# A change to a kernel

A Trainium2 kernel in raw Bass. Each change is traced through the code before it is run; then its result is given, and at the end why.

## The inputs

From the reference program:

~~~python
kernel_name = 'mk_gnn_ffn_d1_gnn_r8_44c12b'
~~~

The reference program's inputs, by name, type and shape:

~~~text
x: float32 [6250, 256]
src: int32 [106250]
dst: int32 [106250]
edge_type_400: int32 [106250]
L0_gnn_rel1: float32 [400, 256]
L0_gnn_W_in1: float32 [256, 256]
L0_gnn_W_out1: float32 [256, 256]
L0_gnn_W_loop1: float32 [256, 256]
L0_gnn_b1: float32 [256]
L0_gnn_rel2: float32 [400, 256]
L0_gnn_W_in2: float32 [256, 256]
L0_gnn_W_out2: float32 [256, 256]
L0_gnn_W_loop2: float32 [256, 256]
L0_gnn_b2: float32 [256]
L0_gnn_res: float32 [1]
L0_gnn_mu_w: float32 [256, 256]
L0_gnn_mu_b: float32 [256]
L0_ffn_Wr: float32 [256, 8]
L0_ffn_br: float32 [8]
L0_ffn_W1: float32 [8, 256, 512]
L0_ffn_b1: float32 [8, 512]
L0_ffn_W2: float32 [8, 512, 256]
L0_ffn_b2: float32 [8, 256]
L0_ffn_gamma: float32 [256]
L0_ffn_beta: float32 [256]
~~~

## The kernel

This version passes the check below. Parts that the changes do not touch are left out, as marked.

~~~python
from contextlib import ExitStack
import concourse.bass as bass
from concourse import mybir
ALU = mybir.AluOpType
# ... lines 5 to 11 stand in the diff
ds = bass.ds
P = 128
NODES, DIM = 6250, 256
DC = DIM // P
CHUNK = 2 * P
CHUNKS = -(-NODES // CHUNK)
NODES_PAD = CHUNKS * CHUNK
EDGES = 106250
HALF = EDGES // 2
GROUP = 4
RING = 16
GROUPS_IN_RING = RING // GROUP
TILES_HALF = -(-HALF // (P * RING)) * RING
TILES = 2 * TILES_HALF
GROUPS = TILES // GROUP
STEPS = TILES // RING
WIN = 64
HOT_ACT = 2
WINDOWS = -(-NODES // WIN)
ACC_W = NODES_PAD
# ... lines 32 to 40 stand in the diff
assert 0 < REST and 2 * REST <= P
HID = 512
HC = HID // P
EXPERTS = 8
# ... lines 45 to 49 left out
def wait_past(eng, sem, value):
    if not isinstance(value, int) or value > 0:
        eng.wait_ge(sem, value)
def wait_apart(eng, sem, value, passed):
    if not isinstance(value, int) or value > 0:
        eng.wait_ge(sem, value)
        eng.sem_inc(passed, 1)
# ... lines 57 to 74 left out
class Scope:
# ... lines 76 to 82 left out
    def sb(self, name, shape, dt=F32):
        return self.ctx.enter_context(self.nc.sbuf_tensor(f"{self.name}_{name}", shape, dt))
    def ps(self, name, shape, dt=F32):
        return self.ctx.enter_context(self.nc.psum_tensor(f"{self.name}_{name}", shape, dt))
    def sem(self, name):
        self.sems.append(self.nc.alloc_semaphore(f"{self.name}_{name}"))
        return self.sems[-1]
def rows_of(dram, c):
    return dram[ds(c * CHUNK, CHUNK), :].rearrange("(j p) d -> p j d", p=P)
def product(pe, out, a, b, first=True, last=True):
# ... lines 93 to 105 stand in the diff
        gmin = group_max[:, 0]
        gmax = group_max[:, 1]
        half_at = s.sb("half_at", [P, GROUPS])
        acc_at = s.sb("acc_at", [P, GROUPS])
        span = s.sb("span", [P, GROUPS])
# ... lines 111 to 115 left out
        mv = s.sb("mv", [P, BUFS, 2, 2])
        rstd = s.sb("rstd", [P, BUFS, 2])
# ... lines 118 to 125 stand in the diff
        zeroed = s.sem("zeroed")
        chain = s.sem("chain")
# ... lines 128 to 136 left out
        passed = s.sem("passed")
        block = ctx.enter_context(nc.Block())
# ... lines 139 to 145 stand in the diff
                wait_past(sp, emb_done, c + 1 - BUFS)
                sp.dma_start(x_rows[:, b], rows_of(x, c)).then_inc(x_in[b], 16)
            def store(c, b, n):
                sp.wait_ge(emb_done, c + 1)
                sp.dma_start(rows_of(emb, c), e_rows[:, b]).then_inc(stored[b], 16)
                sp.wait_ge(copied, c + 1)
                sp.dma_start(emb_t[ds(c, 1)].rearrange("o p f -> p (o f)"),
                             e_t[:, b].rearrange("p k n -> p (k n)")).then_inc(stored[b], 16)
# ... lines 154 to 160 stand in the diff
        def _(pool):
            pool.memset(K["ident"][:], 0.0).then_inc(consts, 1)
            pool.memset(K["ones_r"][:].bitcast(F32), 1.0).then_inc(consts, 1)
            pool.iota(K["type_of"][:], [[P, RCHUNKS]], base=0, channel_multiplier=1,
                      allow_small_or_imprecise_dtypes=True).then_inc(consts, 1)
            pool.memset(K["minus_half"][:], -0.5).then_inc(consts, 1)
            pool.memset(K["eps"][:], EPS).then_inc(consts, 1)
            pool.memset(K["zeros"][:], 0.0).then_inc(consts, 1)
            pool.iota(K["node_iota"][:], [[1, WIN]], base=0, channel_multiplier=0,
                      allow_small_or_imprecise_dtypes=True).then_inc(consts, 1)
            pool.iota(half_at[:], [[ACC_W, 2], [0, GROUPS // 2]], base=0, channel_multiplier=0,
                      allow_small_or_imprecise_dtypes=True).then_inc(consts, 1)
# ... lines 173 to 179 stand in the diff
            def inverse_deviation(c, b, n):
                pool.wait_ge(mv_done, 2 * c + 2)
                wait_past(pool, emb_done, c + 1 - BUFS)
                pool.tensor_tensor(rstd[:, b], mv[:, b, :, 1], K["eps"][:], ALU.add).then_inc(rstd_done, 1)
                pool.wait_ge(rstd_done, 2 * c + 1)
                pool.tensor_tensor(rstd[:, b], rstd[:, b], K["minus_half"][:, 0:2], ALU.pow).then_inc(rstd_done, 1)
            over_chunks(pool, (0, inverse_deviation), ring=BUFS)
        @block.vector
        def _(dve):
# ... lines 189 to 200 stand in the diff
            def moments(c, b, n):
                dve.wait_ge(x_in[b], 16 * (n + 1))
# ... lines 203 to 205 left out
                for j in range(2):
                    wait_apart(dve, stats_done, 2 * c + 1 + j, passed)
                    dve.bn_aggr(mv[:, b, j], stats[:, b, j]).then_inc(mv_done, 1)
            def normalize(c, b, n):
# ... lines 210 to 212 left out
                for j in range(2):
                    ins = dve.tensor_scalar(e_rows[:, b, j], x_rows[:, b, j], mv[:, b, j, 0:1],
                                            rstd[:, b, j:j + 1], ALU.subtract, ALU.mult)
                ins.then_inc(emb_done, 1)
            over_chunks(dve, (0, moments), (1, normalize), ring=BUFS)
            dve.wait_ge(reduced, 1)
            dve.wait_ge(consts, 9)
            dve.tensor_tensor(span[:], gmax, gmin, ALU.add).then_inc(chain, 1)
            dve.tensor_tensor(K["dst_rel"][:].rearrange("p (g t) -> p g t", t=GROUP),
                              K["dst"][:].rearrange("p (g t) -> p g t", t=GROUP),
                              gmin.unsqueeze(2).to_broadcast([P, GROUPS, GROUP]), ALU.add).then_inc(chain, 1)
# ... lines 224 to 238 stand in the diff
            def transpose(c, b, n):
                pe.wait_ge(emb_done, c + 1)
                wait_past(pe, copied, c + 1 - BUFS)
                for k in range(DC):
                    for j in range(2):
                        ins = pe.transpose(tr[b][:, k, j * P:(j + 1) * P],
                                           e_rows[:, b, j, k * P:(k + 1) * P], K["ident"][:])
                ins.then_inc(tr_done, 1)
            over_chunks(pe, (0, transpose), ring=BUFS)
        @block.scalar
        def _(act):
            def copy(c, b, n):
                act.wait_ge(tr_done, c + 1)
                wait_past(act, stored[b], 32 * n)
                act.copy(e_t[:, b], tr[b][:]).then_inc(copied, 1)
            def clear(c, b, n):
# ... lines 255 to 263 stand in the diff
    def turn(i, q):
        for lag, stage in stages:
            step = i + (q - lag) // GROUPS_IN_RING
            g = GROUPS_IN_RING * i + q - lag
            if not isinstance(g, int) or 0 <= g < GROUPS:
                stage(g, (q - lag) % GROUPS_IN_RING, step)
    apart = 2 if rolled else STEPS
    for i in range(apart):
        for q in range(GROUPS_IN_RING):
            turn(i, q)
    if rolled:
        with eng.Fori(apart, STEPS) as i:
            for q in range(GROUPS_IN_RING):
# ... lines 277 to 289 stand in the diff
        m_hi = s.sb("m_hi", [P, 2, GROUP, DIM + 2], F32R)
        m_lo = s.sb("m_lo", [P, 2, GROUP, DIM], F32R)
        sel = s.sb("sel", [P, GROUPS_IN_RING, (GROUP + 1) * WIN], F32R)
        sums_sb = s.sb("sums_sb", [WIN, 2, DIM + 2])
# ... lines 294 to 305 stand in the diff
        hot_act = s.sem("hot_act")
        rel_done = s.sem("rel_done")
        selected = s.sem("selected")
        messages = s.sem("messages")
        hi_done = s.sem("hi_done")
        lo_done = s.sem("lo_done")
        filled = s.sem("filled")
        summed = s.sem("summed")
        sums_copied = s.sem("sums_copied")
        turned = s.sem("turned")
        acc_added = s.sem("acc_added")
        deg_added = s.sem("deg_added")
        win_step = s.sem("win_step")
        win_selected = s.sem("win_selected")
        win_summed = s.sem("win_summed")
        win_added = s.sem("win_added")
# ... lines 322 to 344 stand in the diff
                                            bass.IndirectOffsetOnAxis(ap=at, axis=0)).then_inc(gathered[q], 16)
            over_groups(pool, (0, gather))
        @block.scalar
        def _(act):
            act.dma_start(rel_sb[:, 0:FULL, :], rel[0:FULL * P, :].rearrange("(c p) d -> p c d", p=P))\
               .then_inc(rel_in, 16)
            act.wait_ge(rel_zero, 1)
            for at in (0, 32):
                act.dma_start(rel_sb[at:at + REST, FULL, :], rel[FULL * P:RELS, :]).then_inc(rel_in, 16)
# ... lines 354 to 365 stand in the diff
                    ins = act.activation(hot[:, q % 2, c], hot[:, q % 2, c].bitcast(F32), ACT.Relu,
                                         bias=1.0, scale=-1.0)
                ins.then_inc(hot_act, 1)
            def copy_sums(g, q, i):
                act.wait_ge(summed, g + 1)
                wait_past(act, turned, g - 1)
# ... lines 372 to 380 stand in the diff
            dve.memset(sel[:].bitcast(F32), 0.0).then_inc(filled, 1)
            dve.memset(m_hi[:, :, :, DIM:].bitcast(F32), 0.0).then_inc(filled, 1)
            dve.wait_ge(filled, 2)
            dve.memset(m_hi[:, :, :, DIM:DIM + 1].bitcast(F32), 1.0).then_inc(filled, 1)
# ... lines 385 to 387 left out
            dve.tensor_tensor(rel_lo[:], rel_sb[:, 0:FULL, :], rel_hi[:, 0:FULL, :].bitcast(F32),
                              ALU.subtract).then_inc(rel_split, 1)
# ... lines 390 to 411 stand in the diff
                                         dst.unsqueeze(2).to_broadcast([P, GROUP, WIN]), ALU.is_equal)
            def add(b, base, acc_at, added, counted):
                part = K["acc"][:, ds(acc_at, WIN), :]
                dve.tensor_tensor(part, part, sums_t[b][:, 0:DC, :].rearrange("p k n -> p n k"),
                                  ALU.add).then_inc(added, 1)
                if first:
                    part = K["deg"][:, ds(base, WIN)]
                    dve.tensor_tensor(part, part, sums_t[b][:, DC, :], ALU.add).then_inc(counted, 1)
            def short():
                def one_window(g, q, i):
                    wait_past(dve, summed, g + 1 - GROUPS_IN_RING)
                    select(sel[:, q, 0:GROUP * WIN].rearrange("p (t n) -> p t n", n=WIN),
                           K["dst_rel"][:, ds(GROUP * g, GROUP)]).then_inc(selected, 1)
                def add_window(g, q, i):
                    base = dve.value_load(K["base"][0:1, ds(g, 1)], min_val=0, max_val=ACC_W - WIN) if first else None
                    acc_at = dve.value_load(K["acc_at"][0:1, ds(g, 1)], min_val=0, max_val=2 * ACC_W - WIN)
                    dve.wait_ge(turned, g + 1)
                    wait_past(dve, acc_added, g)
# ... lines 430 to 440 stand in the diff
                    with dve.Fori(0, WINDOWS) as w:
                        dve.wait_ge(win_step, g * (2 * WINDOWS + 1) + 2 * w + 1)
                        dve.tensor_scalar(win_base[:], win_base[:], float(WIN), None, ALU.add).then_inc(win_step, 1)
                        dve.wait_ge(win_step, g * (2 * WINDOWS + 1) + 2 * w + 2)
                        dve.tensor_scalar(shifted[:], K["dst"][:, ds(GROUP * g, GROUP)], win_base[:, 0:1], None,
                                          ALU.subtract).then_inc(win_step, 1)
                        dve.wait_ge(win_step, g * (2 * WINDOWS + 1) + 2 * w + 3)
# ... lines 448 to 454 stand in the diff
                short()
            with dve.Else():
                long()
        @block.tensor
# ... lines 459 to 468 stand in the diff
                            ins = pe.matmul(rg[q % 2][:, t, :], hot[:, q % 2, c, t * P:(t + 1) * P], part[:, c, :],
                                            start=(c == 0 and part is rel_hi), stop=(c == FULL))
                ins.then_inc(rel_done, 1)
            def short():
                def one_window(g, q, i):
                    pe.wait_ge(selected, g + 1)
                    pe.wait_ge(lo_done, g + 1)
                    wait_past(pe, sums_copied, g - 1)
                    for t in range(GROUP):
                        lhs = sel[:, q, t * WIN:t * WIN + P]
                        pe.matmul(sums[q % 2][:], lhs, m_hi[:, q % 2, t, :], start=(t == 0), stop=False)
                        ins = pe.matmul(sums[q % 2][:, 0:DIM], lhs, m_lo[:, q % 2, t, :], start=False,
                                        stop=(t == GROUP - 1))
                    ins.then_inc(summed, 1)
                def turn_over(g, q, i):
                    pe.wait_ge(sums_copied, g + 1)
                    if first:
                        wait_past(pe, deg_added, g - 1)
                    wait_apart(pe, acc_added, g - 1, passed)
                    for k in range(DC):
                        ins = pe.transpose(sums_t[q % 2][:, k, :], sums_sb[:, q % 2, k * P:(k + 1) * P],
                                           K["ident"][0:WIN, 0:WIN])
                    if first:
                        ins = pe.transpose(sums_t[q % 2][:, DC, :],
# ... lines 493 to 499 stand in the diff
                        for part in (m_hi, m_lo):
                            for t in range(GROUP):
                                ins = pe.matmul(sums_t[0][:, k, :], part[:, q % 2, t, k * P:(k + 1) * P],
                                                sel[:, q, t * WIN:(t + 1) * WIN], start=(part is m_hi and t == 0),
                                                stop=(part is m_lo and t == GROUP - 1))
                    if first:
                        for t in range(GROUP):
                            ins = pe.matmul(sums_t[0][:, DC, :], K["ones_r"][:], sel[:, q, t * WIN:(t + 1) * WIN],
                                            start=(t == 0), stop=(t == GROUP - 1))
                    return ins
                def all_windows(g, q, i):
                    wait_apart(pe, lo_done, g + 1, passed)
                    with pe.Fori(0, WINDOWS) as w:
                        pe.wait_ge(win_selected, g * WINDOWS + w + 1)
                        pe.wait_ge(win_added, g * WINDOWS + w + 1)
                        if first:
                            pe.wait_ge(win_deg, g * WINDOWS + w + 1)
# ... lines 517 to 523 stand in the diff
            with pe.Else():
                long()
def phase_dense(nc, K, layer, prev_t, next_t, next_rows, W_in, W_out, W_loop, b, tail=None):
    first = layer == 0
    with ExitStack() as ctx:
        s = Scope(nc, ctx, f"dense{layer}")
        n_mat = 3 if first else 4
# ... lines 531 to 585 left out
        passed = s.sem("passed")
        act_passed = s.sem("act_passed")
        sp_passed = s.sem("sp_passed")
        def sums(h, c):
# ... lines 590 to 596 left out
        block = ctx.enter_context(nc.Block())
# ... lines 598 to 603 left out
        def _(sp):
# ... lines 605 to 610 left out
            if not first:
                sp.dma_start(mub_sb[:], mu_b.partition_broadcast(P)).then_inc(w_in, 16)
                sp.dma_start(K["wr"][:], Wr.rearrange("(c p) e -> p c e", p=P)).then_inc(route_in, 16)
                sp.dma_start(K["br"][:], br.partition_broadcast(P)).then_inc(route_in, 16)
            def load(c, b, n, d, m):
                wait_past(sp, h_done, c + 1 - DEEP)
                sp.dma_start(prev[:, d].rearrange("p k n -> p (k n)"),
                             prev_t[ds(c, 1)].rearrange("o p f -> p (o f)")).then_inc(prev_in[d], 16)
# ... lines 619 to 640 left out
            for k in range(2):
                times = (CHUNKS + 1 - k) // 2
                sp.wait_ge(rows_out[k], 16 * times)
                sp.wait_ge(t_out[k] if first else x2_out[k], 16 * times)
        @block.gpsimd
        def _(pool):
# ... lines 647 to 657 left out
            def add_bias(c, b, n, d, m):
                pool.wait_ge(x_in[b], 16 * (n + 1))
                pool.tensor_tensor(xb[:, b], xb[:, b], mub_sb[:].unsqueeze(1).to_broadcast([P, 2, DIM]),
                                   ALU.add).then_inc(xb_done, 1)
            def inverse_deviation(c, b, n, d, m):
                pool.wait_ge(mv_done, 2 * c + 2)
                wait_past(pool, rows_done, c - 1)
                pool.tensor_tensor(rstd[:, b], mv[:, b, :, 1], K["eps"][:], ALU.add).then_inc(rstd_done, 1)
# ... lines 666 to 679 left out
        def _(dve):
# ... lines 681 to 696 left out
                dve.scalar_tensor_tensor(h_t[:, b], h_t[:, b], K["res"][:, 0:1], prev[:, d], ALU.mult,
                                         ALU.add).then_inc(h_done, 1)
# ... lines 699 to 708 left out
            def normalize(c, b, n, d, m):
# ... lines 710 to 712 left out
                for j in range(2):
                    ins = dve.tensor_scalar(rows[:, b, j], x2[:, b, j], mv[:, b, j, 0:1], rstd[:, b, j:j + 1],
# ... lines 715 to 728 left out
        def _(pe):
            pe.wait_ge(w_split, 2)
            def linear(c, b, n, d, m):
# ... lines 732 to 735 left out
                for o in range(DC):
# ... lines 737 to 740 left out
                    for h in range(2):
                        for k in range(DC):
                            ins = product(pe, lin[b][:, o, :], [v[:, h, k, cols] for v in w],
                                          [v[:, b, h, k] for v in scaled], False, h == 1 and k == DC - 1)
                ins.then_inc(lin_done, 1)
            def to_rows(c, b, n, d, m):
                pe.wait_ge(h_done, c + 1)
                wait_past(pe, rows_done, c - 1)
                for j in range(2):
                    for k in range(DC):
                        ins = pe.transpose(tr[b][:, j, k * P:(k + 1) * P], h_t[:, b, k, j * P:(j + 1) * P],
                                           K["ident"][:])
                ins.then_inc(tr_done, 1)
            def project(c, b, n, d, m):
                pe.wait_ge(h_lo, c + 1)
                wait_past(pe, x2_done, c - 1)
                for j in range(2):
                    for k in range(DC):
                        ins = product(pe, mu[b][:, j, :], [v[:, k, j * P:(j + 1) * P] for v in h_parts],
                                      [v[:, 3, k, :] for v in w], k == 0, k == DC - 1)
                ins.then_inc(mu_done, 1)
            def to_columns(c, b, n, d, m):
                pe.wait_ge(rows_done, c + 1)
                wait_past(pe, cols_hi, c - 1)
                for k in range(DC):
                    for j in range(2):
                        ins = pe.transpose(tr[b][:, k, j * P:(j + 1) * P], rows[:, b, j, k * P:(k + 1) * P],
# ... lines 768 to 829 left out
def phase_ffn(nc, K, x2_dram, xl_dram, W1, b1, W2, b2, gamma, beta, out):
    with ExitStack() as ctx:
        s = Scope(nc, ctx, "ffn")
        U = TOP * HC
        area = K["in_deg"][:]
        used = 0
        def carve(*shape, part):
# ... lines 837 to 840 left out
            at = part[:, used:used + size]
# ... lines 842 to 867 left out
        top = s.sb("top", [P, 8])
# ... lines 869 to 905 left out
        passed = s.sem("passed")
        block = ctx.enter_context(nc.Block())
        @block.sync
        def _(sp):
            sp.dma_start(affine[:, 0], gamma.partition_broadcast(P)).then_inc(small_in, 16)
            sp.dma_start(affine[:, 1], beta.partition_broadcast(P)).then_inc(small_in, 16)
            sp.wait_ge(top_ready, 1)
            chosen = [sp.value_load(top_i[0:1, k:k + 1], min_val=0, max_val=EXPERTS - 1) for k in range(TOP)]
            for k, e in enumerate(chosen):
                sp.dma_start(w1_raw[:, k], W1[ds(e, 1)].rearrange("o (c p) f -> p (o c) f", p=P)).then_inc(w1_in[k], 16)
                sp.dma_start(b1_sb[:, k], b1[ds(e, 1)].rearrange("o (c p) -> p (o c)", p=P),
                             allow_slow_non_contiguous=True).then_inc(b1_in, 16)
            for k, e in enumerate(chosen):
                sp.dma_start(w2_raw[:, k], W2[ds(e, 1)].rearrange("o (c p) d -> p (o c) d", p=P)).then_inc(experts_in, 16)
                sp.dma_start(b2_sb[:, k], b2[ds(e, 1)].rearrange("o d -> (o d)").partition_broadcast(P)).then_inc(experts_in, 16)
            def load(c, b, n):
                wait_past(sp, o_done, c - 1)
                sp.dma_start(xl[:, b], rows_of(xl_dram, c)).then_inc(rows_in[b], 16)
                sp.dma_start(x2[:, b], rows_of(x2_dram, c)).then_inc(rows_in[b], 16)
            def store(c, b, n):
                sp.wait_ge(o_done, c + 1)
                sp.dma_start(rows_of(out, c), o[:, b]).then_inc(stored[b], 16)
            over_chunks(sp, (0, load), (2, store))
            for k in range(2):
                sp.wait_ge(stored[k], 16 * ((CHUNKS + 1 - k) // 2))
        @block.gpsimd
        def _(pool):
            pool.wait_ge(small_in, 32)
            pool.wait_ge(weighted, 4)
            def add_bias(c, b, n):
                pool.wait_ge(rows_in[b], 32 * (n + 1))
                pool.tensor_tensor(xl[:, b], xl[:, b], affine[:, 2].unsqueeze(1).to_broadcast([P, 2, DIM]),
                                   ALU.add).then_inc(biased, 1)
                pool.tensor_tensor(x2[:, b], x2[:, b], affine[:, 1].unsqueeze(1).to_broadcast([P, 2, DIM]),
                                   ALU.add).then_inc(biased, 1)
            def inverse_deviation(c, b, n):
                pool.wait_ge(mv_done, 2 * c + 2)
                wait_past(pool, z_done, 2 * c - 2)
                pool.tensor_tensor(rstd[:, b], mv[:, b, :, 1], K["eps"][:], ALU.add).then_inc(rstd_done, 1)
                pool.wait_ge(rstd_done, 2 * c + 1)
                pool.tensor_tensor(rstd[:, b], rstd[:, b], K["minus_half"][:, 0:2], ALU.pow).then_inc(rstd_done, 1)
            over_chunks(pool, (0, add_bias), (0, inverse_deviation))
        @block.vector
        def _(dve):
            links = 0
            def link(ins):
                nonlocal links
                links += 1
                ins.then_inc(routed, 1)
# ... lines 955 to 957 left out
            dve.tensor_copy(mean_b, mean[:].unsqueeze(2).to_broadcast([P, DC, P])).then_inc(mean_ready, 1)
# ... lines 959 to 984 left out
            for k in range(TOP):
                dve.tensor_scalar(w2_raw[:, k], w2_raw[:, k], w_top[:, k:k + 1], None, ALU.mult).then_inc(weighted, 1)
            dve.tensor_scalar(affine[:, 2], b2_sb[:, 0], w_top[:, 0:1], None, ALU.mult).then_inc(weighted, 1)
            dve.wait_ge(weighted, 3)
            dve.scalar_tensor_tensor(affine[:, 2], b2_sb[:, 1], w_top[:, 1:2], affine[:, 2], ALU.mult,
                                     ALU.add).then_inc(weighted, 1)
# ... lines 991 to 994 left out
            def low(half):
                def stage(c, b, n):
                    dve.wait_ge(hid_hi, 2 * c + half + 1)
                    at = slice(half * U // 2, (half + 1) * U // 2)
# ... lines 999 to 1001 left out
            def moments(c, b, n):
                dve.wait_ge(down_done, c + 1)
                dve.wait_ge(biased, 2 * c + 2)
                dve.tensor_tensor(y[:, b], down[b][:], xl[:, b], ALU.add).then_inc(y_done, 1)
# ... lines 1006 to 1008 left out
                for j in range(2):
                    wait_apart(dve, stats_done, 2 * c + 1 + j, passed)
                    dve.bn_aggr(mv[:, b, j], stats[:, b, j]).then_inc(mv_done, 1)
            def finish(c, b, n):
                dve.wait_ge(rstd_done, 2 * c + 2)
                for j in range(2):
                    dve.tensor_scalar(y[:, b, j], y[:, b, j], mv[:, b, j, 0:1], rstd[:, b, j:j + 1],
                                      ALU.subtract, ALU.mult).then_inc(z_done, 1)
                dve.wait_ge(z_done, 2 * c + 2)
                dve.tensor_tensor(y[:, b], y[:, b], affine[:, 0].unsqueeze(1).to_broadcast([P, 2, DIM]),
                                  ALU.mult).then_inc(g_done, 1)
                dve.wait_ge(g_done, c + 1)
                wait_past(dve, stored[b], 16 * n)
                dve.tensor_tensor(o[:, b], y[:, b], x2[:, b], ALU.add).then_inc(o_done, 1)
            over_chunks(dve, (2, moments), (0, low(0)), (2, finish), (0, low(1)), (0, w2_low))
        @block.tensor
        def _(pe):
            pe.wait_ge(mean_ready, 1)
            for k in range(DC):
                ins = pe.matmul(route[:, 0:EXPERTS], mean_b[:, k], K["wr"][:, k], start=(k == 0), stop=(k == DC - 1))
            ins.then_inc(logits_done, 1)
            def widen(c, b, n):
                for u in range(U):
# ... lines 1032 to 1034 left out
                    for k in range(DC):
                        ins = product(pe, up[u % 4][:, 0:CHUNK],
# ... lines 1037 to 1039 left out
                    ins.then_inc(up_done, 1)
            def narrow(c, b, n):
# ... lines 1042 to 1045 left out
                for j in range(2):
                    for u in range(U):
                        ins = product(pe, down[b][:, j, :], [h[:, b, u, j * P:(j + 1) * P] for h in hid],
                                      [w[:, u // HC, u % HC] for w in w2],
                                      u == 0, u == U - 1)
                ins.then_inc(down_done, 1)
            over_chunks(pe, (0, widen), (1, narrow))
        @block.scalar
        def _(act):
# ... lines 1055 to 1059 left out
            for k in range(TOP):
                act.wait_ge(w1_in[k], 16)
                act.copy(w1[0][:, k], w1_raw[:, k]).then_inc(w1_hi, 1)
            act.wait_ge(b1_in, 16 * TOP)
            def w2_high(c, *place):
                if isinstance(c, int) and c == 0:
                    act.wait_ge(weighted, 2)
                    act.copy(w2[0], w2_raw).then_inc(w2_split, 1)
# ... lines 1068 to 1076 left out
            def high(half):
                def stage(c, b, n):
                    act.wait_ge(gelu_done, U * c + (half + 1) * U // 2)
                    wait_past(act, down_done, c - 1)
                    act.copy(hid[0][:, b, half * U // 2:(half + 1) * U // 2], full[:, half]).then_inc(hid_hi, 1)
                return stage
            over_chunks(act, (0, gelu(0)), (0, high(0)), (0, gelu(1)), (0, high(1)), (0, w2_high))
def build(nc, a, out):
    emb = nc.dram_tensor("emb", [NODES_PAD, DIM], F32, kind="Internal").ap()
    emb_t = nc.dram_tensor("emb_t", [CHUNKS, P, DC * CHUNK], F32, kind="Internal").ap()
# ... lines 1087 to 1093 stand in the diff
        def keep(name, shape, dt=F32):
            K[name] = ctx.enter_context(nc.sbuf_tensor(name, shape, dt))
        for name, shape, alias, alias_shape in (("acc", [P, 2 * ACC_W, DC], "ln_parts", [P, 2, CHUNKS, DC, CHUNK]),
                                                ("deg", [P, ACC_W], "in_deg", [P, ACC_W])):
            at = -(-nc.sbuf_base // 32) * 32
            keep(name, shape)
            K[alias] = nc.alloc_sbuf_tensor_at(alias, alias_shape, F32R, offset=at)
# ... lines 1101 to 1106 stand in the diff
        keep("eps", [P, 2])
        keep("zeros", [P, CHUNK, DC])
        keep("node_iota", [P, WIN])
        keep("res", [P, 1])
        keep("node_sums", [P, DC, CHUNKS])
        with ExitStack() as edge_tables:
# ... lines 1113 to 1125 stand in the diff
                    a["L0_gnn_b2"], (a["x"], a["L0_gnn_mu_w"], a["L0_gnn_mu_b"], x2, xl, a["L0_ffn_Wr"],
                                          a["L0_ffn_br"]))
# ... lines 1128 to 1141 left out
    arrays["src"] = np.ascontiguousarray(by_tiles(arrays["src"], 0).T)
    arrays["edge_type_400"] = by_tiles(arrays["edge_type_400"], 0).reshape(-1)
    arrays["dst"] = np.ascontiguousarray(by_tiles(arrays["dst"], FAR).T)
# ... lines 1145 to 1153 left out
~~~

## The check

Each version is built for the chip and then run in the instruction-level simulator with its race detector on. The run must end, and the outputs must be finite and agree with the reference within bounds. A version can fail by a data race, a semaphore race, a deadlock, NaN or inf, wrong values, a read of memory that it has not written, or a refusal by the build. The simulator fills memory that was never written with NaN and refuses most reads of bytes that still belong to an earlier tile. The race detector takes semaphore waits and drains, with what follows from them, as order. Queue order serves between TensorE's matmuls and transposes, except in the row-tile case below; on another engine it does not order a compute instruction's write after an earlier compute instruction's read, whatever the distance. It also counts as data races, when nothing orders them, two engines on one PSUM bank and 32-partition quadrant, reads included; two matmuls from different row tiles of one tiling mode into one bank and quadrant; and two Pool instructions in which different Q7 cores both read or both write the same 16 partitions, the cores being counted from each operand's start partition. A wait on an engine's compute instruction covers its earlier compute instructions. Most reads of SBUF or PSUM bytes last written under another tensor's name are refused, padding included.

## Change 1, to the kernel above

~~~diff
--- before.py
+++ after.py
@@ -5,7 +5,6 @@
 ACT = mybir.ActivationFunctionType
 F32 = mybir.dt.float32
 I32 = mybir.dt.int32
-I16 = mybir.dt.int16
 U32 = mybir.dt.uint32
 F32R = mybir.dt.float32r
 AX_X = mybir.AxisListType.X
@@ -32,9 +31,8 @@
 assert NODES - 1 + WIN <= ACC_W
 FAR = 16384
 RELS = 400
-COPIES = 4
-SHARE = P // COPIES
-PAIR = 2 * GROUP * P
+TYPE_ROWS = GROUPS // 2
+assert TYPE_ROWS <= P
 FULL = RELS // P
 REST = RELS - FULL * P
 RCHUNKS = FULL + 1
@@ -93,13 +91,12 @@
     pe.matmul(out, a[1], b[0], start=first, stop=False)
     pe.matmul(out, a[0], b[1], start=False, stop=False)
     return pe.matmul(out, a[0], b[0], start=False, stop=last)
-def phase_setup(nc, K, x, dst_tiles, src_tiles, res, emb, emb_t, types, types_16):
+def phase_setup(nc, K, x, dst_tiles, src_tiles, res, emb, emb_t, types):
     with ExitStack() as ctx:
         s = Scope(nc, ctx, "set")
         dst_i = s.sb("dst_i", [P, TILES], I32)
         neg = s.sb("neg", [P, TILES])
-        types_i = s.sb("types_i", [P, TILES], I32)
-        types_h = s.sb("types_h", [P, TILES], I16)
+        types_i = s.sb("types_i", [P, 2 * GROUP * P], I32)
         real = s.sb("real", [P, TILES])
         row_max = s.sb("row_max", [P, 2, GROUPS])
         group_max = s.sb("group_max", [P, 2, GROUPS])
@@ -118,8 +115,6 @@
         tr = [s.ps(f"tr{b}", [P, DC, CHUNK]) for b in range(BUFS)]
         dst_in = s.sem("dst_in")
         types_in = s.sem("types_in")
-        types_cast = s.sem("types_cast")
-        types_out = s.sem("types_out")
         res_in = s.sem("res_in")
         src_in = s.sem("src_in")
         consts = s.sem("consts")
@@ -139,7 +134,7 @@
         @block.sync
         def _(sp):
             sp.dma_start(dst_i[:], dst_tiles).then_inc(dst_in, 16)
-            sp.dma_start(types_i[:], types.rearrange("(p k) -> p k", p=P)).then_inc(types_in, 16)
+            sp.dma_start(types_i[0:TYPE_ROWS], types.rearrange("(p k) -> p k", p=TYPE_ROWS)).then_inc(types_in, 16)
             sp.dma_start(K["res"][:], res.partition_broadcast(P)).then_inc(res_in, 16)
             sp.dma_start(K["src"][:], src_tiles).then_inc(src_in, 16)
             def load(c, b, n):
@@ -154,7 +149,6 @@
             over_chunks(sp, (0, load), (3, store), ring=BUFS)
             sp.wait_ge(res_in, 16)
             sp.wait_ge(src_in, 16)
-            sp.wait_ge(types_out, 16 * COPIES)
             for b in range(BUFS):
                 sp.wait_ge(stored[b], 32 * -(-(CHUNKS - b) // BUFS))
         @block.gpsimd
@@ -173,7 +167,7 @@
             pool.wait_ge(consts, 8)
             pool.affine_select(out=K["ident"][:], in_=K["ident"][:], compare_op=ALU.not_equal, fill=1.0,
                                base=0, pattern=[[-1, P]], channel_multiplier=1).then_inc(consts, 1)
-            pool.wait_ge(chain, 5)
+            pool.wait_ge(chain, 6)
             pool.partition_all_reduce(group_max[:].rearrange("p h g -> p (h g)"),
                                       row_max[:].rearrange("p h g -> p (h g)"), P,
                                       bass.bass_isa.ReduceOp.max).then_inc(reduced, 1)
@@ -189,12 +183,12 @@
             dve.wait_ge(dst_in, 16)
             dve.tensor_copy(K["dst"][:], dst_i[:]).then_inc(chain, 1)
             dve.wait_ge(types_in, 16)
-            dve.tensor_copy(types_h[:], types_i[:]).then_inc(types_cast, 1)
+            dve.tensor_copy(K["typ"][0:TYPE_ROWS], types_i[0:TYPE_ROWS]).then_inc(chain, 1)
             dve.wait_ge(chain, 1)
             dve.tensor_scalar(neg[:], K["dst"][:], -1.0, None, ALU.mult).then_inc(chain, 1)
             dve.scalar_tensor_tensor(real[:], K["dst"][:], float(FAR), K["dst"][:],
                                      ALU.is_lt, ALU.mult).then_inc(chain, 1)
-            dve.wait_ge(chain, 3)
+            dve.wait_ge(chain, 4)
             for h, v in enumerate((neg, real)):
                 dve.tensor_reduce(row_max[:, h], v[:].rearrange("p (g t) -> p g t", t=GROUP), AX_X,
                                   ALU.max).then_inc(chain, 1)
@@ -224,15 +218,16 @@
             dve.tensor_scalar(K["base"][:], gmin, -1.0, None, ALU.mult).then_inc(chain, 1)
             dve.tensor_tensor(acc_at[:], half_at[:], gmin, ALU.subtract).then_inc(chain, 1)
             dve.tensor_copy(K["half_at"][:], half_at[:]).then_inc(chain, 1)
-            dve.wait_ge(chain, 10)
+            dve.wait_ge(chain, 11)
             dve.tensor_copy(K["acc_at"][:], acc_at[:]).then_inc(chain, 1)
             dve.tensor_reduce(span_max[:], span[:], AX_X, ALU.max).then_inc(chain, 1)
-            dve.wait_ge(chain, 12)
+            dve.wait_ge(chain, 13)
             dve.tensor_copy(K["span"][:], span_max[:]).then_inc(chain, 1)
             dve.tensor_scalar(K["type_of"][32:64, FULL:], K["type_of"][32:64, FULL:], -32.0, None,
                               ALU.add).then_inc(chain, 1)
-            dve.wait_ge(chain, 14)
+            dve.wait_ge(chain, 15)
             dve.tensor_scalar(K["minus_type"][:], K["type_of"][:], -1.0, None, ALU.mult).then_inc(chain, 1)
+            dve.tensor_copy(K["ident_r"][:], K["ident"][:]).then_inc(chain, 1)
         @block.tensor
         def _(pe):
             pe.wait_ge(consts, 9)
@@ -255,9 +250,6 @@
                 for h in range(2):
                     act.copy(K["acc"][:, ds(h * ACC_W + c * CHUNK, CHUNK), :], K["zeros"][:]).then_inc(zeroed, 1)
                 act.copy(K["deg"][:, ds(c * CHUNK, CHUNK)], K["zeros"][:, :, 0]).then_inc(zeroed, 1)
-            act.wait_ge(types_cast, 1)
-            for r in range(COPIES):
-                act.dma_start(types_16[ds(r, 1)].rearrange("o (p k) -> p (o k)", p=P), types_h[:]).then_inc(types_out, 16)
             act.wait_ge(consts, 8)
             over_chunks(act, (0, copy), (0, clear), ring=BUFS)
 def over_groups(eng, *stages, rolled=False):
@@ -277,13 +269,13 @@
                 turn(i, q)
     for t in range(max(lag for lag, _ in stages)):
         turn(STEPS + t // GROUPS_IN_RING, t % GROUPS_IN_RING)
-def phase_edges(nc, K, layer, nodes, rel, types):
+def phase_edges(nc, K, layer, nodes, rel):
     first = layer == 0
     with ExitStack() as ctx:
         s = Scope(nc, ctx, f"edge{layer}")
         rel_hi = s.sb("rel_hi", [P, RCHUNKS, DIM], F32R)
         rel_lo = s.sb("rel_lo", [P, FULL, DIM], F32R)
-        typ = s.sb("typ", [P, GROUPS_IN_RING // 2, 2, GROUP * P], I16)
+        pick = s.sb("pick", [P, P], F32R)
         hot = s.sb("hot", [P, 2, RCHUNKS, GROUP * P], F32R)
         xg = s.sb("xg", [P, RING, DIM])
         rel_sb = xg[:, RING - RCHUNKS:RING, :]
@@ -294,12 +286,15 @@
         shifted = s.sb("shifted", [P, GROUP])
         win_base = s.sb("win_base", [P, 1])
         rg = [s.ps(f"rg{b}", [P, GROUP, DIM]) for b in range(2)]
-        sums = [s.ps(f"sums{b}", [P, DIM + 2]) for b in range(2)]
-        sums_t = [s.ps(f"sums_t{b}", [P, DC + 1, WIN]) for b in range(2)]
+        typ = [s.ps(f"typ{b}", [P, GROUP * P]) for b in range(2)]
+        small = [s.ps(f"small{b}", [P, 512]) for b in range(2)]
+        sums = [v[:, 0:DIM + 2] for v in small]
+        sums_t = [v[:, 512 - (DC + 1) * WIN:].rearrange("p (k n) -> p k n", n=WIN) for v in small]
         rel_zero = s.sem("rel_zero")
         rel_in = s.sem("rel_in")
         rel_split = s.sem("rel_split")
-        typ_in = [s.sem(f"typ_in{b}") for b in range(GROUPS_IN_RING // 2)]
+        picked = s.sem("picked")
+        typ_done = s.sem("typ_done")
         gathered = [s.sem(f"gathered{q}") for q in range(GROUPS_IN_RING)]
         hot_done = s.sem("hot_done")
         distances = s.sem("distances")
@@ -322,23 +317,12 @@
         win_deg = s.sem("win_deg")
         passed = s.sem("passed")
         block = ctx.enter_context(nc.Block())
-        @block.sync
-        def _(sp):
-            def load(g, q, i):
-                if q % 2 == 0:
-                    wait_past(sp, hot_done, g + 2 - GROUPS_IN_RING)
-                    wait_past(sp, hot_act, g + 2 - GROUPS_IN_RING)
-                    for r in range(COPIES):
-                        sp.dma_start(typ[r * SHARE:(r + 1) * SHARE, q // 2].rearrange("p a e -> p (a e)"),
-                                     types[ds(r, 1), ds(g * GROUP * P, PAIR)].rearrange("o e -> (o e)").partition_broadcast(SHARE))\
-                          .then_inc(typ_in[q // 2], 16)
-            over_groups(sp, (0, load))
         @block.gpsimd
         def _(pool):
             def gather(g, q, i):
                 if isinstance(g, int) and g == GROUPS_IN_RING - 1:
                     pool.wait_ge(rel_split, 3)
-                wait_past(pool, lo_done, g + 1 - GROUPS_IN_RING)
+                wait_past(pool, messages, g + 1 - GROUPS_IN_RING)
                 for t in range(GROUP):
                     at = K["src"][:, GROUP * g + t:GROUP * g + t + 1]
                     pool.indirect_dma_start(xg[:, GROUP * q + t, :], None, nodes,
@@ -354,12 +338,12 @@
             def high(g, q, i):
                 act.wait_ge(messages, g + 1)
                 wait_past(act, summed, g - 1)
-                act.copy(m_hi[:, q % 2, :, 0:DIM], xg[:, GROUP * q:GROUP * (q + 1), :]).then_inc(hi_done, 1)
+                act.copy(m_hi[:, q % 2, :, 0:DIM], rg[q % 2][:]).then_inc(hi_done, 1)
             def one_hot(g, q, i):
-                act.wait_ge(typ_in[q // 2], 16 * COPIES * (i + 1))
+                act.wait_ge(typ_done, g + 1)
                 wait_past(act, rel_done, g - 1)
                 for c in range(HOT_ACT):
-                    act.activation(hot[:, q % 2, c], typ[:, q // 2, q % 2], ACT.Abs,
+                    act.activation(hot[:, q % 2, c], typ[q % 2][:], ACT.Abs,
                                    bias=K["minus_type"][:, c:c + 1]).then_inc(distances, 1)
                 for c in range(HOT_ACT):
                     act.wait_ge(distances, HOT_ACT * g + c + 1)
@@ -372,9 +356,9 @@
                 act.copy(sums_sb[:, q % 2], sums[q % 2][0:WIN, :]).then_inc(sums_copied, 1)
             widest = act.value_load(K["span"][0:1, 0:1], min_val=0, max_val=2 * FAR)
             with act.If(widest < WIN):
-                over_groups(act, (4, copy_sums), (0, one_hot), (2, high), rolled=True)
+                over_groups(act, (2, high), (4, copy_sums), (0, one_hot))
             with act.Else():
-                over_groups(act, (0, one_hot), (2, high), rolled=True)
+                over_groups(act, (2, high), (0, one_hot), rolled=True)
         @block.vector
         def _(dve):
             dve.memset(rel_sb[:, FULL, :], 0.0).then_inc(rel_zero, 1)
@@ -390,22 +374,21 @@
             dve.tensor_tensor(rel_hi[32:32 + REST, FULL, :], rel_sb[32:32 + REST, FULL, :],
                               rel_hi[32:32 + REST, FULL, :].bitcast(F32), ALU.subtract).then_inc(rel_split, 1)
             def one_hot(g, q, i):
-                dve.wait_ge(typ_in[q // 2], 16 * COPIES * (i + 1))
+                dve.wait_ge(typ_done, g + 1)
                 wait_past(dve, rel_done, g - 1)
                 for c in range(HOT_ACT, RCHUNKS):
-                    ins = dve.tensor_scalar(hot[:, q % 2, c], typ[:, q // 2, q % 2], K["type_of"][:, c:c + 1], None,
+                    ins = dve.tensor_scalar(hot[:, q % 2, c], typ[q % 2][:], K["type_of"][:, c:c + 1], None,
                                             ALU.is_equal)
                 ins.then_inc(hot_done, 1)
             def message(g, q, i):
                 at = slice(GROUP * q, GROUP * (q + 1))
                 dve.wait_ge(gathered[q], 16 * GROUP * (i + 1))
                 dve.wait_ge(rel_done, g + 1)
-                dve.tensor_tensor(xg[:, at, :], xg[:, at, :], rg[q % 2][:], ALU.mult).then_inc(messages, 1)
+                dve.tensor_tensor(rg[q % 2][:], xg[:, at, :], rg[q % 2][:], ALU.mult).then_inc(messages, 1)
             def low(g, q, i):
                 dve.wait_ge(hi_done, g + 1)
                 wait_past(dve, summed, g - 1)
-                dve.tensor_tensor(m_lo[:, q % 2], xg[:, GROUP * q:GROUP * (q + 1), :],
-                                  m_hi[:, q % 2, :, 0:DIM].bitcast(F32),
+                dve.tensor_tensor(m_lo[:, q % 2], rg[q % 2][:], m_hi[:, q % 2, :, 0:DIM].bitcast(F32),
                                   ALU.subtract).then_inc(lo_done, 1)
             def select(out, dst):
                 return dve.tensor_tensor(out, K["node_iota"][:].unsqueeze(1).to_broadcast([P, GROUP, WIN]),
@@ -430,11 +413,16 @@
                     if first:
                         wait_past(dve, deg_added, g)
                     add(q % 2, base, acc_at, acc_added, deg_added)
-                over_groups(dve, (0, one_hot), (1, one_window), (2, message), (5, add_window), (3, low), rolled=True)
+                over_groups(dve, (2, message), (0, one_hot), (1, one_window), (5, add_window), (2, low))
             def long():
                 dve.sem_inc(win_added, 1)
                 if first:
                     dve.sem_inc(win_deg, 1)
+                def pick_row(g, q, i):
+                    if q % 2 == 0:
+                        wait_past(dve, typ_done, g)
+                        dve.tensor_copy(pick[0:TYPE_ROWS], K["ident"][0:TYPE_ROWS, ds(2 * i + q // 2, 1)]
+                                        .to_broadcast([TYPE_ROWS, P])).then_inc(picked, 1)
                 def all_windows(g, q, i):
                     half_at = dve.value_load(K["half_at"][0:1, ds(g, 1)], min_val=0, max_val=ACC_W)
                     dve.memset(win_base[:], -float(WIN)).then_inc(win_step, 1)
@@ -448,7 +436,7 @@
                         select(sel[:, q, 0:GROUP * WIN].rearrange("p (t n) -> p t n", n=WIN), shifted[:]).then_inc(win_selected, 1)
                         dve.wait_ge(win_summed, g * WINDOWS + w + 1)
                         add(0, w * WIN, half_at + w * WIN, win_added, win_deg)
-                over_groups(dve, (0, one_hot), (2, message), (3, low), (3, all_windows), rolled=True)
+                over_groups(dve, (0, pick_row), (2, message), (0, one_hot), (2, low), (3, all_windows), rolled=True)
                 dve.wait_ge(win_added, GROUPS * WINDOWS + 1)
             widest = dve.value_load(K["span"][0:1, 0:1], min_val=0, max_val=2 * FAR)
             with dve.If(widest < WIN):
@@ -459,10 +447,20 @@
         def _(pe):
             pe.wait_ge(rel_split, 3)
             pe.wait_ge(filled, 3)
+            def spread_types(g, q, i):
+                wait_past(pe, hot_done, g - 1)
+                wait_past(pe, hot_act, g - 1)
+                if isinstance(g, int):
+                    row = K["ident_r"][0:TYPE_ROWS, g // 2:g // 2 + 1].to_broadcast([TYPE_ROWS, P])
+                else:
+                    pe.wait_ge(picked, 2 * i + q // 2 + 1)
+                    row = pick[0:TYPE_ROWS, :]
+                pe.matmul(typ[q % 2][:], row, K["typ"][0:TYPE_ROWS, q % 2 * GROUP * P:(q % 2 + 1) * GROUP * P],
+                          start=True, stop=True).then_inc(typ_done, 1)
             def relation_rows(g, q, i):
                 pe.wait_ge(hot_done, g + 1)
                 pe.wait_ge(hot_act, g + 1)
-                wait_past(pe, messages, g - 1)
+                wait_past(pe, lo_done, g - 1)
                 for t in range(GROUP):
                     for c in range(RCHUNKS):
                         for part in (rel_hi, rel_lo) if c < FULL else (rel_hi,):
@@ -493,7 +491,7 @@
                                            sums_sb[:, q % 2, DIM:DIM + 1].to_broadcast([WIN, P]),
                                            K["ident"][0:WIN, 0:WIN])
                     ins.then_inc(turned, 1)
-                over_groups(pe, (1, relation_rows), (3, one_window), (4, turn_over), rolled=True)
+                over_groups(pe, (0, spread_types), (1, relation_rows), (3, one_window), (4, turn_over))
             def long():
                 def sum_window(q):
                     for k in range(DC):
@@ -517,7 +515,7 @@
                         sum_window(q).then_inc(win_summed, 1)
                     pe.wait_ge(win_added, (g + 1) * WINDOWS + 1)
                     pe.sem_inc(summed, 1)
-                over_groups(pe, (1, relation_rows), (3, all_windows), rolled=True)
+                over_groups(pe, (0, spread_types), (1, relation_rows), (3, all_windows), rolled=True)
             widest = pe.value_load(K["span"][0:1, 0:1], min_val=0, max_val=2 * FAR)
             with pe.If(widest < WIN):
                 short()
@@ -1087,7 +1085,6 @@
     h = nc.dram_tensor("h", [NODES_PAD, DIM], F32, kind="Internal").ap()
     h_t = nc.dram_tensor("h_t", [CHUNKS, P, DC * CHUNK], F32, kind="Internal").ap()
     x2 = nc.dram_tensor("x2", [NODES_PAD, DIM], F32, kind="Internal").ap()
-    types_16 = nc.dram_tensor("types_16", [COPIES, TILES * P], I16, kind="Internal").ap()
     xl = nc.dram_tensor("xl", [NODES_PAD, DIM], F32, kind="Internal").ap()
     with ExitStack() as ctx:
         K = {}
@@ -1101,6 +1098,7 @@
             assert nc.sbuf_base == at + 4 * shape[1] * (shape[2] if len(shape) == 3 else 1)
         keep("ident", [P, P])
         keep("ones_r", [P, P], F32R)
+        keep("ident_r", [P, P], F32R)
         keep("type_of", [P, RCHUNKS])
         keep("minus_type", [P, RCHUNKS])
         keep("minus_half", [P, 2])
@@ -1113,13 +1111,13 @@
             for name, shape, dt in (("dst", [P, TILES], F32), ("dst_rel", [P, TILES], F32),
                                     ("base", [P, GROUPS], I32), ("acc_at", [P, GROUPS], I32),
                                     ("half_at", [P, GROUPS], I32), ("span", [P, 1], I32),
-                                    ("src", [P, TILES], I32)):
+                                    ("src", [P, TILES], I32), ("typ", [P, 2 * GROUP * P], F32R)):
                 K[name] = edge_tables.enter_context(nc.sbuf_tensor(name, shape, dt))
-            phase_setup(nc, K, a["x"], a["dst"], a["src"], a["L0_gnn_res"], emb, emb_t, a["edge_type_400"], types_16)
-            phase_edges(nc, K, 0, emb, a["L0_gnn_rel1"], types_16)
+            phase_setup(nc, K, a["x"], a["dst"], a["src"], a["L0_gnn_res"], emb, emb_t, a["edge_type_400"])
+            phase_edges(nc, K, 0, emb, a["L0_gnn_rel1"])
             phase_dense(nc, K, 0, emb_t, h_t, h, a["L0_gnn_W_in1"], a["L0_gnn_W_out1"], a["L0_gnn_W_loop1"],
                         a["L0_gnn_b1"])
-            phase_edges(nc, K, 1, h, a["L0_gnn_rel2"], types_16)
+            phase_edges(nc, K, 1, h, a["L0_gnn_rel2"])
         keep("wr", [P, DC, EXPERTS])
         keep("br", [P, EXPERTS])
         phase_dense(nc, K, 1, h_t, None, None, a["L0_gnn_W_in2"], a["L0_gnn_W_out2"], a["L0_gnn_W_loop2"],
~~~

### Trace

1. Hunks in order.
- Constants: I16, COPIES, SHARE and PAIR go; TYPE_ROWS = GROUPS // 2 arrives.
- Setup: `types_i` becomes [P, 1024]; `types_h`, `types_cast`, `types_out` and the DRAM stores go; `K["typ"]` and `K["ident_r"]` are written; the `chain` waits move by one.
- Edge allocations: SBUF `typ` goes, `pick` arrives; PSUM `typ[2]` arrives; `sums` and `sums_t` become views of one `small[b]`.
- Semaphores: `typ_in` goes; `picked` and `typ_done` arrive; the sync block is removed.
- Gather waits on `messages`; messages are written into `rg`; high and low read `rg`.
- Both one_hots read PSUM `typ[q % 2]`; stage orders, lags and `rolled` change; `spread_types` and `pick_row` are added; relation_rows waits on `lo_done`.
- build: `types_16` goes; `ident_r` and `typ` are kept.

2. Shapes. HALF = 53125, so TILES_HALF = 26 * 16 = 416, TILES = 832, GROUPS = 208, STEPS = 52, TYPE_ROWS = 104. The type array has 832 * 128 = 106496 elements, and 106496 / 104 = 1024 per row, equal to 2 * GROUP * P. Row g // 2, half g % 2 holds group g's 512 values. `q % 2` equals g % 2 because there are four groups per step. The indexing closes.

3. Setup counts. DVE increments: dst 1, typ 2, neg 3, real 4, and the two row_max 5 and 6. Pool waits 6. Then span 7, dst_rel 8, base 9, acc_at 10, half_at 11, with wait 11; the acc_at copy and span_max give 13, with wait 13; the span copy and type_of give 15, with wait 15. All agree. `wait_ge(chain, 1)` can only be met once the first copy, of dst, has completed, since the VectorE queue is strict FIFO.

4. SBUF space in bytes, tensors padded to 32. Kept: acc 102400, deg 25600, ident, ones_r and ident_r 1536, four small ones 128, zeros 2048, node_iota 256, res 32, node_sums 224, giving 132224. Tables: three of 3328, three of 832, span 32, typ 4096, giving 148832. Edge phase: rel_hi 4096, rel_lo 3072, pick 512, hot 16384, xg 16384, m_hi 8256, m_lo 8192, sel 5120, sums_sb 2080, shifted and win_base 64, giving 64160. The sum is 212992, exactly 208 KiB. It fits with nothing to spare.

5. PSUM space: each `rg` is 4 KiB, two banks, so four for both. `typ` takes two, `small` takes two. All eight banks are used. Inside `small[b]`, sums holds columns 0 to 257 and sums_t holds 320 to 511, so the bytes are disjoint but the bank is one.

6. Operands. `spread_types` multiplies a one-hot row selector [104, 128] by [104, 512], giving one full bank; K is 104 and both operands start at partition 0. `ident_r` and `K["typ"]` are F32R and written by DVE copies in setup, before the edge phase. The selector picks a single integer of at most nine bits, so the product has no sum to round. In message, low and one_hot DVE has at most one PSUM tensor input. `rg` is written as fp32. Legal.

7. Does the new order deadlock? At step m, DVE message(m-2) needs `rel_done >= m-1`, from PE step m-1, which needs hot(m-2) and `lo_done >= m-3`, both earlier. DVE one_hot(m) needs spread_types(m), which needs only hot counts of m-1. ACT copy_sums(m-4) needs PE one_window(m-4) at PE step m-1, needing low(m-4) at DVE step m-2. add_window(m-5) needs turn_over(m-5) at PE step m-1. Every edge points backwards, so no cycle appears.

8. `rg` life: PE relation_rows(g) waits `lo_done >= g-1`, which covers low(g-2). ACT high waits `messages >= g+1`, and DVE low waits `hi_done >= g+1`. The three engines take turns on the pair's banks. The xg slot is last read by message(g-4), covered by gather's `wait_past(pool, messages, g + 1 - GROUPS_IN_RING)`. Closed.

9. The type bank. Do ACT and DVE read it together? For g = 0, PE writes typ[0] and sets `typ_done` to 1. ACT has `act.wait_ge(typ_done, g + 1)`, then `act.activation(hot[:, q % 2, c], typ[q % 2][:], ACT.Abs, ...)` for c = 0 and 1. DVE has `dve.wait_ge(typ_done, g + 1)`, then `dve.tensor_scalar(hot[:, q % 2, c], typ[q % 2][:], ...)` for c = 2 and 3. Both read all 128 partitions of the same bank. The only other wait in each stage ahead of these reads is on `rel_done`, skipped at g = 0. ACT signals `distances` and `hot_act`, and DVE's one_hot waits for neither; DVE signals `hot_done`, and ACT waits for it nowhere in the stage. Nothing orders the two reads.

10. Could disjoint output chunks or read-only access excuse it? The Trainium skill's PSUM page says that VectorE and ScalarE on one bank and quadrant at once raise PSUM_COLLISION, reads against reads included. The check counts this pair too. Before the change, `typ` was in SBUF, where these two readers are harmless. At a middle group, g = 100, the waits become `typ_done >= 101` and `rel_done >= 99` on both engines, again common ones. The conflict repeats for every group, in the short and the long path.

11. The shared `small` bank. DVE add_window(g) reads sums_t[g % 2] at DVE step g+5. PE one_window(g+2), at PE step g+5, writes sums of the same bank, waiting for `selected >= g+3` (DVE step g+3), `lo_done >= g+3` (DVE step g+4) and `sums_copied >= g+1`. relation_rows(g+4) ahead of it needs `hot_done >= g+5`, from DVE step g+4. None covers add_window(g). With g = 0, PE's write for group 2 can meet DVE's read for group 0. The `acc_added` wait stands in turn_over, issued after one_window. This is a second bank conflict.

12. Accumulation bits in `small`: one_window(g) completes its matmuls before turn_over's transposes are issued, so no open group has its bits cleared by another. No wrong value from this source.

13. `pick_row` in the long path: it waits for `typ_done >= g` before overwriting, and PE waits for `picked >= 2i + q // 2 + 1`. For i = 2, q = 2 that is 6, the sixth pick. Counts agree.

14. Weighing: counts, shapes, space and progress close. Step 9 is unordered on every schedule and is met at the first group; step 11 follows a few groups later. The forecast is a data race, first on the PSUM bank of `typ[0]` between ScalarE and VectorE.

Verdict before the run: it fails with a data race (chance of passing: 4 in 100).

### Result

The version was refused by the build.

~~~text
AssertionError: ran out of SBUF while allocating tensor edge0_sums_sb (dt.float32[64, 2, 258]); need 2064B, have 1984B (base=227360, top=229344)
  line 1149, in kernel: build(nc, args, out)
  line 1117, in build: phase_edges(nc, K, 0, emb, a["L0_gnn_rel1"])
  line 285, in phase_edges: sums_sb = s.sb("sums_sb", [WIN, 2, DIM + 2])
  line 82, in sb: return self.ctx.enter_context(self.nc.sbuf_tensor(f"{self.name}_{name}", shape, dt))
~~~

## Trying a fix

`edge0_sums_sb` needs 2064 B; 1984 B remain between base 227360 and top 229344. Step 4's sizes before it sum to 210848, so allocation starts at 16512, and step 4 left no room for that start. With padding, `sums_sb`, `shifted` and `win_base` need 2144: 160 short. The change drops SBUF `typ` (4096) but adds table `typ` (4096), `ident_r` (512) and `pick` (512), turning 864 spare bytes into that shortage. `pick` sets it off: it stores one column 128 times, although `spread_types` already broadcasts an `ident_r` column. A repair must free 160 bytes; one column frees 480. The refusal also hid steps 9 and 11: DVE `one_hot` must follow ACT's two reads of `typ`, and PE `one_window` must follow `add_window` of two groups earlier.

~~~diff
--- before.py
+++ after.py
@@ -276,5 +276,5 @@
         rel_hi = s.sb("rel_hi", [P, RCHUNKS, DIM], F32R)
         rel_lo = s.sb("rel_lo", [P, FULL, DIM], F32R)
-        pick = s.sb("pick", [P, P], F32R)
+        pick = s.sb("pick", [P, 1], F32R)
         hot = s.sb("hot", [P, 2, RCHUNKS, GROUP * P], F32R)
         xg = s.sb("xg", [P, RING, DIM])
@@ -376,4 +376,5 @@
             def one_hot(g, q, i):
                 dve.wait_ge(typ_done, g + 1)
+                dve.wait_ge(distances, HOT_ACT * g + HOT_ACT)
                 wait_past(dve, rel_done, g - 1)
                 for c in range(HOT_ACT, RCHUNKS):
@@ -422,6 +423,6 @@
                     if q % 2 == 0:
                         wait_past(dve, typ_done, g)
-                        dve.tensor_copy(pick[0:TYPE_ROWS], K["ident"][0:TYPE_ROWS, ds(2 * i + q // 2, 1)]
-                                        .to_broadcast([TYPE_ROWS, P])).then_inc(picked, 1)
+                        dve.tensor_copy(pick[0:TYPE_ROWS],
+                                        K["ident"][0:TYPE_ROWS, ds(2 * i + q // 2, 1)]).then_inc(picked, 1)
                 def all_windows(g, q, i):
                     half_at = dve.value_load(K["half_at"][0:1, ds(g, 1)], min_val=0, max_val=ACC_W)
@@ -455,5 +456,5 @@
                 else:
                     pe.wait_ge(picked, 2 * i + q // 2 + 1)
-                    row = pick[0:TYPE_ROWS, :]
+                    row = pick[0:TYPE_ROWS, :].to_broadcast([TYPE_ROWS, P])
                 pe.matmul(typ[q % 2][:], row, K["typ"][0:TYPE_ROWS, q % 2 * GROUP * P:(q % 2 + 1) * GROUP * P],
                           start=True, stop=True).then_inc(typ_done, 1)
@@ -471,4 +472,7 @@
                 def one_window(g, q, i):
                     pe.wait_ge(selected, g + 1)
+                    wait_past(pe, acc_added, g - 1)
+                    if first:
+                        wait_past(pe, deg_added, g - 1)
                     pe.wait_ge(lo_done, g + 1)
                     wait_past(pe, sums_copied, g - 1)
~~~

The edge phase then ends at 229024, below 229344. ACT finishes both `Abs` reads before DVE reads `typ`; its stages ahead of them need only `message(m-2)`, which DVE issues earlier in step m. PE `one_window(m-3)` waits for `add_window(m-5)`, which needs only turned data of PE step m-1, so no cycle appears. The main risk is `phase_dense`, whose left-out allocations now stand above 4608 more kept bytes; a further hidden bank conflict is less likely. Chance of passing: 64 in 100.

The patched version passed the check.

The run confirms that the space now suffices; it was not on a chip, and neither pair of waits was tested alone. The patch cures the fault for the check, keeps the change, and gives up the overlap of DVE's and ACT's reads of `typ`. ACT could wait for `hot_done` instead, so DVE "must follow" is too strong. "Left no room for that start" is false for most of it: the figure of 208 KiB already leaves out 16384 of the 16512 bytes. Step 4 missed only the other 128, and the 32 between the top, 229344, and 224 KiB. "Need only `message(m-2)`" omits waits such as `summed` and `typ_done`; "needs only turned data" omits `acc_added`. The 4608 bytes hold for the first dense phase, 512 for the second.

## Why change 1 failed

The rule that decides the case is that the padded sum of all live tensors, those placed on another's bytes left out, must fit between the address at which allocation starts and the top. The message gives the top, 229344, and its base less the sizes before it gives the start, 16512, so 212832 bytes are there; the SBUF page of the Trainium skill gives only about 208 KiB usable. The change needs 212992. Before the change the kept tensors, the tables and the edge phase took 211968 bytes padded, 1024 under 208 KiB. That margin covered the 160 bytes of small reserves, and no exact knowledge of either end was needed.

On a chip. The build refuses this version, so no program exists and nothing reaches a chip.

The trace in hindsight. Step 4 went wrong. Its total is right, but it concluded "It fits with nothing to spare". It took an approximate size for an exact limit, with nothing else allocated. The few reserved bytes stand only in the message, yet the printed code showed that the change filled the approximate limit to the byte. That should have left the space open as the leading risk, since a build refusal comes before any race.

Step 14 repeated the error when it said that space closes, and ranked the races first for that reason. The races of steps 9 and 11 were never run in the failing version. The patched version orders both pairs, by DVE's wait for `distances` in `one_hot` and TensorE's waits for `acc_added` and, in the first layer, `deg_added` in `one_window`. Its pass does not show what the check would have reported without them.

To carry over. When a change moves or adds SBUF tables in a kernel near 208 KiB, treat a padded total that meets the approximate limit exactly as a probable refusal, because a few small reserved bytes decide it, and the build comes before any race.
